# A change to a kernel

A Trainium2 kernel in raw Bass. Each change is traced through the code before it is run; then its result is given, and at the end why.

## The inputs

The reference program's inputs, by name, type and shape:

~~~text
x: float32 [8, 256, 128]
ctx_1024: float32 [8, 512, 128]
mask_SxS2_bk1: bool [256, 512]
L0_attn_Wq: float32 [128, 128]
L0_attn_bq: float32 [128]
L0_attn_Wk: float32 [128, 128]
L0_attn_bk: float32 [128]
L0_attn_Wv: float32 [128, 128]
L0_attn_bv: float32 [128]
L0_attn_Wo: float32 [128, 128]
L0_attn_bo: float32 [128]
L0_xattn_q_w: float32 [128, 128]
L0_xattn_q_b: float32 [128]
L0_xattn_k_w: float32 [128, 128]
L0_xattn_k_b: float32 [128]
L0_xattn_v_w: float32 [128, 128]
L0_xattn_v_b: float32 [128]
L0_xattn_o_w: float32 [128, 128]
L0_xattn_o_b: float32 [128]
L0_ffn_Wg: float32 [128, 8]
L0_ffn_bg: float32 [8]
L0_ffn_We: float32 [8, 128, 128]
L0_ffn_be: float32 [8, 128]
L1_attn_w_in: float32 [384, 128]
L1_attn_b_in: float32 [384]
L1_attn_w_out: float32 [128, 128]
L1_attn_b_out: float32 [128]
L1_xattn_Wq: float32 [128, 128]
L1_xattn_Wk: float32 [128, 128]
L1_xattn_Wv: float32 [128, 128]
L1_xattn_Wo: float32 [128, 128]
L1_xattn_lambda_param: float32 []
L1_xattn_ln1_g: float32 [128]
L1_xattn_ln1_b: float32 [128]
L1_xattn_ln2_g: float32 [128]
L1_xattn_ln2_b: float32 [128]
L1_xattn_ffn_w1: float32 [128, 512]
L1_xattn_ffn_b1: float32 [512]
L1_xattn_ffn_w2: float32 [512, 128]
L1_xattn_ffn_b2: float32 [128]
L1_ffn_w_up: float32 [512, 128]
L1_ffn_w_down: float32 [128, 512]
~~~

## The kernel

This version passes the check below. Parts that the changes do not touch are left out, as marked.

~~~python
from contextlib import ExitStack
from dataclasses import dataclass, field
from functools import partial
import numpy as np
import concourse.bass as bass
from concourse import mybir
F32 = mybir.dt.float32
BF16 = mybir.dt.bfloat16
U8 = mybir.dt.uint8
ALU = mybir.AluOpType
ACT = mybir.ActivationFunctionType
AX = mybir.AxisListType
P = 128
B, S, D, SK = 8, 256, 128, 512
TQ, TK = S // P, SK // P
NE, FF = 8, 512
FC = FF // P
PARTS = 3
Q_OF = (0, 0, 0, 1, 2, 1)
K_OF = (1, 2, 0, 0, 0, 1)
# ... lines 21 to 26 stand in the diff
HEADS = (16, 16, 16, 8)
HD = tuple(D // h for h in HEADS)
KEYS = (S, SK, S, SK)
GROUPS = tuple(h // 4 for h in HEADS)
SCALE = (1.0, 8 ** -0.5, 8 ** -0.5, 16 ** -0.5)
MAX_UNITS = (0, 8, 4, 8)
EXP_UNITS = (2, 8, 4, 8)
V_AT = ((8, 17), (8, 17), (8, 17), (0,))
PROBS, QUAD, AHEAD = 8, 4, 2
# ... lines 36 to 42 stand in the diff
SEEN = 0.05
LEAVES = dict(pe=0.17, act=0.11, dve=0.08, pool=0.06, sp=0.0)
# ... lines 45 to 57 stand in the diff
    "pool": [("values 0", 4.1, (), 0.0), ("forms", 4.6, (), 0.0), ("values 1", 2.3, (), 0.0), ("window", 3.7, (), 0.0), ("values 2", 2.3, (), 0.0)]
            + [(f"ternary {i}", TERNARY_US[i % 5], ("alpha",), 0.0) for i in range(TERNARY)],
    "act": [("masks", 2.0, (), 13.0), ("lambda", 0.2, (), ROWS_LAND), ("magnitudes", 1.25, (), 16.0)],
    "dve": [("keys 0", 3.9, (), 3.0), ("queries 0", 1.8, (), 0.0), ("own", 0.3, ("forms",), 0.0), ("keys 1", 2.3, (), 0.0), ("queries 1", 1.8, (), 0.0),
# ... lines 62 to 71 left out
def take_steps(p):
# ... lines 73 to 76 left out
    if p == 0:
        steps += [("dve", "relu", 0.45, ("q kept",)), ("dve", "values", 1.09, ("v", "relu")), ("pe", "keys", 0.33, ("values",)),
                  ("act", "part 0", 0.71, ("values",)), ("pool", "qf", 0.3, ("values",)), ("act", "keys kept", 0.27, ("keys",)),
                  ("pool", "k parts", 1.96, ("part 0", "keys")), ("dve", "q parts", 1.9, ("part 0", "qf")), ("pe", "kv", 1.03, ("keys kept",)),
                  ("dve", "kv kept", 0.68, ("kv",)), ("sp", "spread 0", 0.95, ("part 0",)), ("sp", "spread 1", 2.25, ("q parts", "k parts"))]
# ... lines 82 to 93 left out
EXPERT_STEPS = norm_steps(" 1", ("updated",)) + [
    ("pe", "logits", 0.51, ("turned kept 1",)), ("dve", "logits kept", 0.4, ("logits",)), ("act", "gate exp", 0.6, ("logits kept",)),
    ("dve", "gating", 2.84, ("gate exp",)), ("pe", "gates", 0.38, ("gating",)), ("act", "gates kept", 0.37, ("gates",)),
    ("pe", "gate bias", 0.8, ("gates kept",)), ("dve", "gate bias kept", 0.5, ("gate bias",))]
for _i in range(4):
    EXPERT_STEPS += [("pe", f"expert {_i}", 1.03, (f"expert {_i - 1} kept" if _i else "gate bias kept",)), ("dve", f"expert {_i} kept", 1.6, (f"expert {_i}",))]
END_STEPS = [("dve", "stats 1", 1.55, ("updated",)), ("pool", "root 1", 1.18, ("stats 1",)), ("dve", "rows 1", 0.61, ("root 1",)),
             ("pool", "ffn bias", 0.75, ("rows 1",)), ("pe", "turned 1", 0.44, ("rows 1",)), ("act", "turned kept 1", 0.37, ("turned 1",)),
             ("pe", "ffn 0", 1.06, ("turned kept 1",)), ("act", "ffn 0 kept", 0.84, ("ffn 0",)), ("pe", "ffn 1", 1.06, ("ffn 0 kept",)),
             ("act", "ffn 1 kept", 0.84, ("ffn 1",)), ("pe", "ffn out", 1.96, ("ffn 1 kept",)), ("dve", "sum", 0.5, ("ffn out", "ffn bias")),
# ... lines 104 to 107 left out
             ("pe", "down", 1.96, ("gelu",)), ("pool", "fold", 2.8, ("square",)), ("pe", "squares", 0.6, ("fold",)), ("dve", "square sums", 0.2, ("squares", "down")),
             ("pool", "root 4", 1.76, ("square sums",)), ("dve", "last", 0.61, ("root 4",)), ("sp", "out", 0.45, ("last",))]
STEPS = {"to0": take_steps(0), "to1": CTX_STEPS + finish_steps(0) + take_steps(1), "to2": finish_steps(1) + EXPERT_STEPS + take_steps(2),
         "to3": CTX_STEPS + finish_steps(2) + take_steps(3), "end": finish_steps(3) + END_STEPS}
# ... lines 112 to 118 stand in the diff
    b: int
    slot: int = -1
    wide: int = -1
    out: int = -1
    stacked: float = 1e9
    maxima: int = 0
    last_max: list = field(default_factory=lambda: [1e9] * 4)
    nm: list = field(default_factory=lambda: [1e9] * 4)
# ... lines 127 to 141 left out
class Event:
    kind: str
    core: object = None
    g: int = 0
    i: int = 0
    n: int = 0
    run: object = None
    made: float = 0.0
    turn: int = 0
    first: bool = False
    last: bool = False
def plan():
    never = 1e9
    free = dict(pe=2.0, act=3.5, dve=2.0, pool=2.4, sp=6.5)
    made, to_make = {}, {e: list(PRELUDE.get(e, ())) for e in ENGINES}
    order = {e: [] for e in ENGINES}
    runs = []
    lane_free = [0.0] * LANES
    ctx_landed = [*CTX_LAND] + [never] * (B - CTXS)
    todo = [("to0", b, 0.0, None) for b in range(B)]
    slot_free, wide_free, out_free, query_free = [0.0] * SLOTS, [0.0] * WIDES, [0.0] * OUTS, [0.0] * QN
    query_of, query_before = {}, {}
    query_run = [None] * QN
    stacked, max_cores, exp_cores = [], [], []
    of = {name: {e: [s for s in steps if s[0] == e] for e in ENGINES} for name, steps in STEPS.items()}
    bank_used = []
    turn_of, row_landed = {}, []
    max_queue, nm_queue, turn_queue, row_queue = [], [], [], []
# ... lines 170 to 175 stand in the diff
    def take(frees):
        i = frees.index(min(frees))
        frees[i] = never
        return i
    def chain_ready(run, step, t):
        _, name, _, needs = step
        last = run.last
        if any(run.at.get(n, never) > t for n in needs):
# ... lines 184 to 188 left out
        if run.name == "end" and name == "turned 1" and made.get(f"ternary {TERNARY - 1}", never) > t:
# ... lines 190 to 194 left out
        if name == "outputs":
            return run.old.kept <= t and (run.name not in ("to1", "to3") or run.at.get("ctx kept", never) <= t)
        if name == "values":
            slot = run.new.slot if run.new.slot >= 0 else slot_free.index(min(slot_free))
            return slot_free[slot] <= t and made.get(f"values {slot}", never) <= t
# ... lines 200 to 210 left out
    while done < B:
        assert t < 3000, "the plan does not end"
        for l in range(LANES):
            if lane_free[l] <= t and (not by_lane[l] or FREES_LANE[by_lane[l][-1].name] in by_lane[l][-1].at):
                begun = len({r.b for r in runs}) - sum(r.name == "end" for r in runs)
                found = [c for c in todo if c[2] <= t and (c[0] != "to0" or begun < ACTIVE)]
                if found:
                    c = min(found, key=lambda c: c[1] + LATER.get((c[0], c[1]), 0))
                    todo.remove(c)
                    name, b, _, old = c
# ... lines 221 to 226 left out
        if max_core is None or max_core.maxima == MAX_UNITS[max_core.p] * GROUPS[max_core.p]:
            found = [c for c in stacked if c.p and c.stacked <= t and c not in max_cores]
# ... lines 229 to 231 left out
        if exp_core is None or exp_next == EXP_UNITS[exp_core.p] * GROUPS[exp_core.p]:
            found = [c for c in stacked if c not in exp_cores and (c.stacked if c.p == 0 else c.rows[0]) <= t]
            if found and ready:
                exp_core = min(found, key=lambda c: max_cores.index(c) if c.p else c.b)
                exp_cores.append(exp_core)
                exp_next = 0
        for e in ENGINES:
            if free[e] > t:
                continue
            found = []
            for l in range(LANES):
# ... lines 243 to 245 left out
                if at_run[e][l] < len(by_lane[l]):
                    run = by_lane[l][at_run[e][l]]
                    step = of[run.name][e][at_step[e][l]]
                    if chain_ready(run, step, t):
                        found.append((RANK["chain on TensorE" if e == "pe" else "chain"] + URGENT.get((run.name, run.b), 0), run.b + CHAIN_OF.index(run.name) + LATER.get((run.name, run.b), 0), "chain", run, step))
            if e == "pe":
                n = len(bank_used)
                bank = n < 2 or bank_used[n - 2] <= t
                if bank and turn_queue and turn_queue[0].core.nm[turn_queue[0].g] <= t:
                    found.append((RANK["turn"], 0, "turn", None, turn_queue[0]))
                elif bank and max_core and max_core.maxima < MAX_UNITS[max_core.p] * GROUPS[max_core.p]:
                    found.append((RANK["max"], 0, "max", None, None))
                u = len(exp_made)
                if exp_core and exp_next < EXP_UNITS[exp_core.p] * GROUPS[exp_core.p]:
                    g = exp_next // EXP_UNITS[exp_core.p]
                    if (u < 2 or exp_made[u - 2] <= t) and (exp_core.p == 0 or exp_core.rows[g] <= t):
# ... lines 262 to 268 stand in the diff
                if (x.core.p > 0) == (e == "act") and x.made <= t and (x.n < PROBS or x.n - PROBS < len(av_done) and av_done[x.n - PROBS] <= t):
                    found.append((RANK["exp"], 0, "exp", None, x))
            if e == "act" and keep_queue:
                k = keep_queue[0]
                if k.made <= t and (k.core.out >= 0 or min(out_free) <= t):
                    found.append((RANK["keep"], 0, "keep", None, k))
            if e == "dve" and max_queue:
                x = max_queue[0]
                if x.made <= t and (x.kind == "max" or turn_of[x] < MROWS or row_landed[turn_of[x] - MROWS] <= t):
# ... lines 278 to 283 stand in the diff
                name, us, _, _ = to_make[e].pop(0)
                order[e].append((t, Event(name)))
                free[e] = t + us
                made[name] = free[e] + SEEN
                continue
            if not found:
                continue
            _, _, kind, run, what = min(found, key=lambda f: f[:2])
            if kind == "chain":
                _, name, us, _ = what
                at_step[e][run.lane] += 1
                order[e].append((t, Event(name, run=run)))
                end = t + us
                busy = t + us - LEAVES[e]
                run.at[name] = end + SEEN
# ... lines 299 to 301 left out
                elif name == "rows" and run.name == "to3":
                    q = take(query_free)
                    query_of[run.b], query_before[run.b], query_run[q] = q, query_run[q], run
                elif name == "outputs":
                    out_free[run.old.out] = end + SEEN
                elif "spread" in name:
                    run.spread = max(run.spread, end + SPREAD_LANDS)
                    run.at[name] = end + SPREAD_LANDS
                elif name == "next ctx" and run.b + CTXS < B:
# ... lines 311 to 325 left out
            elif kind in ("max", "turn") and e == "pe":
                if kind == "turn":
                    ev = turn_queue.pop(0)
                    us = TURN_PE
                    turn_of[ev] = len(turn_of)
                else:
                    core, j = max_core, max_core.maxima
                    ev = Event("max", core, j // MAX_UNITS[core.p], j % MAX_UNITS[core.p])
                    core.maxima += 1
                    us = MAX_PE[core.p]
                    if ev.i == MAX_UNITS[core.p] - 1:
                        nm_queue.append(Event("nm", core, ev.g))
                        turn_queue.append(Event("turn", core, ev.g))
                ev.n = len(bank_used)
                bank_used.append(never)
                order[e].append((t, ev))
                free[e] = t + us - LEAVES[e]
                ev.made = t + us + SEEN
                max_queue.append(ev)
            elif kind == "max":
                ev = max_queue.pop(0)
                us = MAX_DVE[ev.core.p] if ev.kind == "max" else TURN_DVE
                order[e].append((t, ev))
                free[e] = t + us - LEAVES[e]
                bank_used[ev.n] = t + us + SEEN
                if ev.kind == "turn":
                    row = Event("row", ev.core, ev.g, 0, ev.n)
                    row.made = t + us + SEEN
                    row_queue.append(row)
                elif ev.i == MAX_UNITS[ev.core.p] - 1:
                    ev.core.last_max[ev.g] = t + us + SEEN
            elif kind == "nm":
                ev = nm_queue.pop(0)
                ev.n = next(x.n for _, x in order["dve"] if x.kind == "max" and x.core is ev.core and x.g == ev.g and x.i == MAX_UNITS[ev.core.p] - 1)
# ... lines 360 to 365 stand in the diff
                free[e] = t + ROW_SP[ev.core.p]
                ev.core.rows[ev.g] = free[e] + ROW_LANDS
                row_landed.append(free[e] + ROW_LANDS)
            elif kind == "exp" and e == "pe":
                core, j, u = exp_core, exp_next, len(exp_made)
                ev = Event("exp", core, j // EXP_UNITS[core.p], j % EXP_UNITS[core.p], u)
# ... lines 372 to 378 stand in the diff
                if exp_next == EXP_UNITS[core.p] * GROUPS[core.p] - EARLY:
                    todo.append((CHAIN_OF[core.p + 1], core.b, t, core))
                elif EXP_UNITS[core.p] * GROUPS[core.p] <= EARLY and exp_next == 1:
                    todo.append((CHAIN_OF[core.p + 1], core.b, t, core))
                if u % QUAD == QUAD - 1:
                    a = Event("av", core, j // QUAD, 0, u // QUAD)
                    a.first, a.last = j == QUAD - 1, exp_next == EXP_UNITS[core.p] * GROUPS[core.p]
                    a.turn = len(exp_cores) - 1
                    av_queue.append(a)
            elif kind == "exp":
                ev = exp_queue.pop(0)
                order[e].append((t, ev))
# ... lines 391 to 396 stand in the diff
                us = AV_SWITCH + QUAD * AV_PE[ev.core.p]
                free[e] = t + us - LEAVES[e]
                av_end = t + us + SEEN
                av_done += [av_end - (QUAD - 1 - (j | (ev.core.p == 0))) * AV_PE[ev.core.p] for j in range(QUAD)]
                if ev.last:
                    k = Event("keep", ev.core, 0, 0, ev.turn)
# ... lines 403 to 407 left out
            elif kind == "keep":
                ev = keep_queue.pop(0)
# ... lines 410 to 412 left out
                order[e].append((t, ev))
                free[e] = t + KEEP_ACT - LEAVES[e]
                keep_done.append(t + KEEP_ACT + SEEN)
                ev.core.kept = t + KEEP_ACT + SEEN
# ... lines 417 to 422 left out
    return order, runs, exp_cores, query_of, query_before, slot_users, wide_users, out_users
ORDER, RUNS, EXP_CORES, QUERY_OF, QUERY_BEFORE, SLOT_USERS, WIDE_USERS, OUT_USERS = plan()
MADE_BY, MADE = [], []
for _, _e in ORDER["pe"]:
    if _e.kind == "exp":
        MADE_BY.append(int(_e.core.p > 0))
        MADE.append(sum(b == MADE_BY[-1] for b in MADE_BY))
UNITS_TO, PHASES_TO = {}, {}
_u = 0
for _i, _c in enumerate(EXP_CORES):
    _u += EXP_UNITS[_c.p] * GROUPS[_c.p]
    UNITS_TO[_c], PHASES_TO[_c] = _u, _i + 1
# ... lines 435 to 440 stand in the diff
SLOT_BEFORE, WIDE_BEFORE, OUT_BEFORE, STACK_TO = {}, {}, {}, {}
for _before, _users in ((SLOT_BEFORE, SLOT_USERS), (WIDE_BEFORE, WIDE_USERS), (OUT_BEFORE, OUT_USERS)):
    for _cores in _users:
        for _i, _c in enumerate(_cores):
            _before[_c] = _cores[_i - 1] if _i else None
for _cores in SLOT_USERS:
    for _i, _c in enumerate(_cores):
# ... lines 448 to 456 left out
FILLS = {name: [what for e, what, _, _ in steps if e == "pe"] for name, steps in STEPS.items()}
# ... lines 458 to 488 left out
def in_plan(engine, prelude, unit, chain_steps):
    begun = {}
    for _, e in ORDER[engine]:
        if e.run is None and e.core is None:
            prelude[e.kind]()
        elif e.run is None:
            unit[e.kind](e)
        else:
            if e.run not in begun:
                steps = chain_steps(e.run)
                begun[e.run] = steps, next(steps)
            steps, name = begun[e.run]
            assert name == e.kind, (engine, name, e.kind)
            begun[e.run] = steps, next(steps, None)
def decoder(nc, x, ctxT, maskq, maskk, weights, columns, rows_in, experts_bias, out):
    with ExitStack() as ctx:
        def sb(name, shape, dt=F32):
            return ctx.enter_context(nc.sbuf_tensor(name, shape, dt))
        def psum(name, shape, dt=F32):
            return ctx.enter_context(nc.psum_tensor(name, shape, dt))
        def sem(name):
            return ctx.enter_context(nc.semaphore(name))
        def sems(n, *names):
            return [[sem(f"{name}_{i}") for i in range(n)] for name in names]
        def sbs(n, name, shape, dt=F32):
            return [sb(f"{name}{i}", shape, dt) for i in range(n)]
        W = sb("W", [P, W_TOTAL])
        col = sb("col", [P, C_TOTAL])
        rows = sb("rows", [P, R_TOTAL])
        ebias = sb("ebias", [NE, D])
        ident = sb("ident", [P, P])
        identb = sb("identb", [P, P], BF16)
        tri = sb("tri", [P, P])
        own = sb("own", [P, 16])
        first = sb("first", [P, NE, NE])
        maskq_add = sb("maskq_add", [P, TQ, SK], BF16)
# ... lines 525 to 530 stand in the diff
        alpha = sb("alpha", [P, 2])
        ones_col = sb("ones_col", [P, 1])
        own_max = sb("own_max", [P, 8])
        X = sbs(B, "X", [P, TQ, D])
        QP = sbs(SLOTS, "QP", [P, 16, S], BF16)
        QW = sbs(WIDES, "QW", [P, 8, S], BF16)
        KS = sbs(SLOTS, "KS", [P, 8, SK], BF16)
        V = sbs(SLOTS, "V", [P, TK, 16, VW])
        KV = sbs(SLOTS, "KV", [P, 16, VW])
        qf = sbs(SLOTS, "qf", [P, P])
        mx = sbs(SLOTS, "mx", [P, TQ, 16])
        nmr = sbs(SLOTS, "nmr", [P, TQ, 16])
        nm = sbs(SLOTS, "nm", [P, TQ, 16, PARTS], BF16)
        mrow = sbs(MROWS, "mrow", [MAX_ROWS, S], BF16)
        OT = sbs(OUTS, "OT", [P, 2, S])
        qn = sbs(QN, "qn", [P, TQ, D])
        cT = sbs(CTXS, "cT", [P, SK])
        xs = sbs(LANES, "xs", [P, FC * S])
        scratch = sbs(LANES, "scratch", [P, PARTS * (S + SK)], BF16)
        hn = sbs(LANES, "hn", [P, TQ, D])
        hT = sbs(LANES, "hT", [P, S])
        An = sbs(LANES, "An", [P, TQ, D])
        stats = sbs(LANES, "stats", [P, TQ, 6])
        mv = sbs(LANES, "mv", [P, TQ, 2])
        rstd = sbs(LANES, "rstd", [P, TQ])
        nshift = sbs(LANES, "nshift", [P, TQ])
# ... lines 557 to 566 left out
        junk = sb("junk", [P, 2, SK], BF16)
        probs = sb("probs", [P, PROBS, FF])
        warm = sb("warm", [P, TQ])
# ... lines 570 to 576 left out
        maskq8 = probs[:, 0, :].bitcast(U8)[:, 0:TQ * SK].rearrange("p (t k) -> p t k", t=TQ)
        maskk8 = probs[:, 1, :].bitcast(U8)[:, 0:TK * S].rearrange("p (t q) -> p t q", t=TK)
        head_of = probs[:, 2, 0:P].rearrange("p (a h) -> p a h", a=8)
        zeros = probs[:, 3, :].bitcast(BF16)[:, 0:ZROWS * S].rearrange("p (c t) -> p c t", c=ZROWS)
        ones = probs[:, 2, P:2 * P]
        bounce = [nc.dram_tensor(f"bounce{l}", (NPROD + ZROWS, P, S + SK), BF16, kind="Internal").ap() for l in range(LANES)]
        mb = psum("mb", [P, 2, 512])
        eb = psum("eb", [P, 2, 512])
        ob = psum("ob", [P, OB, 512])
        side = psum("side", [P, LANES, 512])
        w_in = [sem(f"w_in{i}") for i in range(len(W_LOADS) - 1)]
        const_in, ctx_in, ebias_in, masks_in, zero_rows, x_out = sem("const_in"), sem("ctx_in"), sem("ebias_in"), sem("masks_in"), sem("zero_rows"), sem("x_out")
        pool_const, forms_ready, window_ready, masks_ready, own_ready = (
            sem("pool_const"), sem("forms_ready"), sem("window_ready"), sem("masks_ready"), sem("own_ready"))
        rows_landed, lambda_exp, magnitudes, magnitude_sums, alpha_ready, ternary_ready = (
            sem("rows_landed"), sem("lambda_exp"), sem("magnitudes"), sem("magnitude_sums"), sem("alpha_ready"), sem("ternary_ready"))
# ... lines 593 to 599 stand in the diff
        stack_in, = sems(SLOTS, "stack_in")
        mrow_in, = sems(MROWS, "mrow_in")
        lane_free, q_spread, k_spread = sems(LANES, "lane_free", "q_spread", "k_spread")
        filled, = sems(LANES, "filled")
        ln_stats, ln_rstd, ln_shift, ln_rows, hT_ready = sems(LANES, "ln_stats", "ln_rstd", "ln_shift", "ln_rows", "hT_ready")
        ctx_kept, q_kept, q_part, k_part = sems(LANES, "ctx_kept", "q_kept", "q_part", "k_part")
        xs_act, xs_ready, qf_ready, kTM_ready = sems(LANES, "xs_act", "xs_ready", "qf_ready", "kTM_ready")
        an_ready, at_ready = sems(LANES, "an_ready", "at_ready")
        gexp_in, gexp_out, gate_ready, gateT_ready, experts_used = sems(LANES, "gexp_in", "gexp_out", "gate_ready", "gateT_ready", "experts_used")
        ffn_kept, acc_biased, sq_ready, rms_sum, rms_root = sems(LANES, "ffn_kept", "acc_biased", "sq_ready", "rms_sum", "rms_root")
# ... lines 610 to 612 left out
        def row(name):
# ... lines 614 to 616 left out
        def q_of(core, h, n=1):
            return QW[core.wide][0:WIDE_ROWS, h:h + n] if core.p == 3 else QP[core.slot][:, h:h + n]
        def k_of(core, h, lo, n):
            return KS[core.slot][0:WIDE_ROWS, h, lo:lo + n] if core.p == 3 else KS[core.slot][:, h // 2, lo:lo + n]
# ... lines 621 to 624 left out
        def slot_emptied(eng, run):
            old = SLOT_BEFORE[run.new]
            if old:
                eng.wait_ge(av_done, UNITS_TO[old])
        class Chain:
            def __init__(self, eng, sem_):
                self.eng, self.sem, self.n = eng, sem_, 0
            def done(self, ins):
                self.n += 1
                ins.then_inc(self.sem, 1)
            def wait(self):
                self.eng.wait_ge(self.sem, self.n)
            def link(self, ins, plain=False):
                self.done(ins)
                self.wait()
                if plain:
                    wait_alone(self.eng)
        block = ctx.enter_context(nc.Block())
        @block.sync
        def _(sp):
# ... lines 645 to 653 left out
            sp.dma_start(rows[:], rows_in.to_broadcast([P, R_TOTAL])).then_inc(rows_landed, 16)
# ... lines 655 to 658 left out
            sp.dma_start(maskk8, maskk.rearrange("(t p) q -> p t q", p=P)).then_inc(masks_in, 16)
            def load_ctx(b):
                sp.dma_start(cT[b % CTXS][:], ctxT[b:b + 1].rearrange("o p t -> p (o t)")).then_inc(ctx_late[b - CTXS] if b >= CTXS else ctx_in, 16)
# ... lines 662 to 669 left out
            def spread(l, part, of, lo, n, landed):
# ... lines 671 to 673 left out
                sp.dma_start(dst, parts[l][:, part, lo:lo + n].unsqueeze(1).to_broadcast([P, len(at), n])).then_inc(landed[l], 16)
# ... lines 675 to 692 left out
            def chain_steps(run):
# ... lines 694 to 705 left out
                sp.wait_ge(zero_rows, 16 * LANES)
# ... lines 707 to 733 left out
                if p == 3 and WIDE_BEFORE[core]:
                    sp.wait_ge(av_done, UNITS_TO[WIDE_BEFORE[core]])
# ... lines 736 to 746 left out
            def row_of_maxima(e):
# ... lines 748 to 756 left out
                else:
                    for r in range(2):
                        at = 64 * r + HALF_ROWS
                        sp.dma_start(QP[core.slot][at:at + MAX_ROWS, 4 * g + r:4 * g + 4:2, :],
                                     row_[:].unsqueeze(1).to_broadcast([MAX_ROWS, 2, S])).then_inc(mrow_in[ring], 16)
# ... lines 762 to 764 left out
        def _(pool):
            chain = Chain(pool, pool_step)
            link, done = chain.link, chain.done
            G = nc.gpsimd
            def select(out_, op, fill, pattern, mult):
                link(G.affine_select(out=out_, in_=out_, compare_op=op, fill=fill, base=0, pattern=pattern, channel_multiplier=mult))
            def select_box(out_, pattern, base):
                link(G.affine_select(out=out_, in_=out_, compare_op=ALU.is_ge, fill=0.0, base=base, pattern=pattern, channel_multiplier=1))
                link(G.affine_select(out=out_, in_=out_, compare_op=ALU.is_gt, fill=0.0, base=PARTS - base,
                                     pattern=[[-a_, n_] for a_, n_ in pattern], channel_multiplier=-1))
            for i, v_ in enumerate((-0.5, 0.5, -1.0, RMS_EPS)):
# ... lines 776 to 779 left out
            select(ident[:], ALU.not_equal, 1.0, [[-1, P]], 1)
# ... lines 781 to 785 left out
            def forms():
                for t_, v_ in ((identb[:], 0.0), (tri[:], 1.0), (head_of, 0.0), (first[:], 1.0), (ones_col[:], 1.0)):
                    done(G.memset(t_, v_))
                link(G.memset(ones, 1.0))
                select(tri[:], ALU.is_ge, 0.0, [[1, P]], -1)
                select(head_of, ALU.not_equal, 1.0, [[-16, 8], [-1, 16]], 1)
                select(identb[:], ALU.not_equal, 1.0, [[-1, P]], 1)
                select(first[:], ALU.is_gt, 0.0, [[1, NE], [-1, NE]], 0)
                G.memset(ssum[0][:], 0.0).then_inc(forms_ready, 1)
            def window():
                done(G.memset(winq_add[:], 0.0))
# ... lines 797 to 804 stand in the diff
                for j, at in enumerate(V_AT[0]):
                    ins = G.memset(V[i][:, :, 8 * j:8 * j + 8, at + 8:at + 9], 1.0)
                ins.then_inc(values_init, 1)
            def ternary(i):
# ... lines 809 to 813 left out
                elif step == 1:
                    link(G.tensor_scalar(under, weight, -1.0, alpha[:, n:n + 1], ALU.mult, ALU.is_gt))
                elif step == 2:
                    link(G.tensor_tensor(over, over, under, ALU.subtract))
                elif step == 3:
# ... lines 819 to 858 left out
            def bias(run, p):
# ... lines 860 to 865 left out
                G.tensor_tensor(X[b][:], X[b][:], row(f"o{p}").unsqueeze(1).to_broadcast([P, TQ, D]), ALU.add).then_inc(x_biased[b], 1)
            def chain_steps(run):
# ... lines 868 to 883 left out
                else:
                    yield "biased"
                    pool.wait_ge(x_updated[b], 4)
                    G.tensor_tensor(X[b][:], X[b][:], row("ln2_b").unsqueeze(1).to_broadcast([P, TQ, D]), ALU.add).then_inc(x_biased[b], 1)
# ... lines 888 to 891 left out
                    G.tensor_tensor(An[l][:], qn_of[b][:], row("ffn2").unsqueeze(1).to_broadcast([P, TQ, D]), ALU.add).then_inc(acc_biased[l], 1)
# ... lines 893 to 912 left out
            def minus_maxima(e):
# ... lines 914 to 917 left out
                n = [nm[slot][:, :, 4 * g:4 * g + 4, a] for a in range(PARTS)]
                done(G.tensor_scalar(n[0], m, -1.0, None, ALU.mult))
                link(G.tensor_scalar(r, m, -1.0, None, ALU.mult))
                link(G.tensor_tensor(r, r, n[0], ALU.subtract))
                link(G.tensor_copy(n[1], r))
                G.tensor_tensor(n[2], r, n[1], ALU.subtract).then_inc(nm_ready, 1)
            prelude = {"forms": forms, "window": window}
            prelude.update({f"values {i}": partial(clear_values, i) for i in range(SLOTS)})
            prelude.update({f"ternary {i}": partial(ternary, i) for i in range(TERNARY)})
            in_plan("pool", prelude, {"nm": minus_maxima}, chain_steps)
        @block.tensor
        def _(pe):
            pe.wait_ge(pool_const, 1)
            def turn(run, k, src):
                l = run.lane
                pe.wait_ge(ln_rows[l], N_TURNS(run) + k)
# ... lines 934 to 936 left out
            def take(run, p, k):
# ... lines 938 to 940 left out
                turn(run, k, qn_of[run.b] if p == 3 else hn[l])
# ... lines 942 to 949 left out
                src = cT[run.b % CTXS] if KEYS[p] == SK else hT[l]
# ... lines 951 to 960 left out
            def finish(run, p):
# ... lines 962 to 964 left out
                pe.wait_ge(out_kept, OB + PHASES_TO[run.old])
# ... lines 966 to 1022 left out
            def chain_steps(run):
# ... lines 1024 to 1028 left out
                if name in ("to1", "to3"):
                    yield "ctx"
                    if run.b < CTXS:
                        pe.wait_ge(ctx_in, 16 * CTXS)
                    else:
                        pe.wait_ge(ctx_late[run.b - CTXS], 16)
                    nc.tensor.matmul(side[:, l, :], w(f"k{PHASE_OF[name]}"), cT[run.b % CTXS][:], start=True, stop=True).then_inc(filled[l], 1)
# ... lines 1036 to 1077 left out
            def scores_for_maxima(e):
# ... lines 1079 to 1083 left out
                if core.p == 2:
                    h = 4 * g + i
                    nc.tensor.matmul(bank[:, 0:P], q_of(core, h)[:, 0, 0:P], k_of(core, h, 0, P), start=True, stop=True)
                    ins = nc.tensor.matmul(bank[:, P:3 * P], q_of(core, h)[:, 0, P:2 * P], k_of(core, h, 0, S), start=True, stop=True)
                else:
                    h, t = 4 * g + i // 2, i % 2
                    ins = nc.tensor.matmul(bank, q_of(core, h)[:, 0, t * P:(t + 1) * P], k_of(core, h, 0, SK), start=True, stop=True)
                ins.then_inc(max_scores, 1)
            def scores(e):
# ... lines 1093 to 1096 left out
                if p and i == 0:
                    n = TURN_N[core, g]
                    pe.wait_ge(mrow_in[n % MROWS], MROW_TO[n])
                if u >= 2:
                    pe.wait_ge(probs_by[MADE_BY[u - 2]], MADE[u - 2])
                bank = eb[:, u % 2, :]
                kt = i // 2
                h = 4 * g + 2 * (i % 2)
                if p == 0:
                    for t in range(TQ):
                        ins = nc.tensor.matmul(bank.rearrange("p (j t q) -> p j t q", j=2, t=TQ)[:, :, t, :], k_of(core, h, t * P, P),
                                               q_of(core, h, 2)[:, :, t * P:(t + 1) * P], start=True, stop=True)
# ... lines 1109 to 1121 stand in the diff
                ins.then_inc(exp_scores, 1)
            def values(core, g, i, u):
                p = core.p
                turn_ = PHASES_TO[core] - 1
                bank = ob[:, turn_ % OB, (g % 2) * S:(g % 2 + 1) * S]
                first_, end = g == 0, g >= GROUPS[p] - 2
                pr = probs[:, u % PROBS, :]
                kt = i // 2
                heads = (2 * (i % 2), 2 * (i % 2) + 1)
                if g == 0 and i == 0:
                    pe.wait_ge(out_kept, turn_ + 1)
                n = (S, P)[kt] if p == 2 else S
                last = 1 if p == 2 else TK - 1
                for j in heads:
                    ins = nc.tensor.matmul(bank[32 * j:32 * j + 32, S - n:S], v_of(core, kt, 4 * g + j), pr[:, (j % 2) * n:(j % 2 + 1) * n],
                                           start=(first_ and kt == 0), stop=(end and kt == last), skip_group_check=True)
                ins.then_inc(av_done, 1)
            def first_values(core, g, u):
                turn_ = PHASES_TO[core] - 1
                bank = ob[:, turn_ % OB, (g % 2) * S:(g % 2 + 1) * S]
                end = g >= GROUPS[0] - 2
                if g == 0:
                    pe.wait_ge(out_kept, turn_ + 1)
                for t in range(TQ):
                    for j in range(4):
                        at = ((j % 2) * TQ + t) * P
                        nc.tensor.matmul(bank[32 * j:32 * j + 32, t * P:(t + 1) * P], v_of(core, t, 4 * g + j), probs[:, (u + j // 2) % PROBS, at:at + P],
                                         start=(g == 0 and t == 0), stop=(end and t == 0), skip_group_check=True)
                for j in range(4):
                    ins = nc.tensor.matmul(bank[32 * j:32 * j + 32, P:2 * P], KV[core.slot][:, 4 * g + j, :], qf[core.slot][:],
                                           start=False, stop=end, skip_group_check=True)
                ins.then_inc(av_done, 2)
            def value_sums(e):
                core, u = e.core, QUAD * e.n
# ... lines 1156 to 1161 stand in the diff
                    return
                for j in range(QUAD):
                    g, i = divmod(QUAD * e.g + j, EXP_UNITS[core.p])
# ... lines 1165 to 1169 left out
            def ready():
                pe.wait_ge(masks_ready, 1)
                pe.wait_ge(window_ready, 1)
            in_plan("pe", {"magnitude sums": sum_magnitudes, "ready": ready},
                    {"max": scores_for_maxima, "turn": turn_maxima, "exp": scores, "av": value_sums}, chain_steps)
        @block.scalar
        def _(act):
# ... lines 1177 to 1182 left out
            def norm(run, k, src, dst):
                l = run.lane
                act.wait_ge(ln_shift[l], N_SHIFTS(run) + k)
                for t in range(TQ):
                    ins = nc.scalar.activation(dst[:, t, :], src[:, t, :], ACT.Identity, bias=nshift[l][:, t:t + 1], scale=rstd[l][:, t:t + 1])
# ... lines 1188 to 1226 left out
            def ctx_keys(run, p):
# ... lines 1228 to 1230 left out
                nc.scalar.activation(xs[l][:, S:S + SK], side[:, l, :], ACT.Identity, bias=c("zero") if p == 3 else c(f"k{p}")).then_inc(ctx_kept[l], 1)
# ... lines 1232 to 1238 left out
            def chain_steps(run):
# ... lines 1240 to 1291 left out
            def exponentials(e):
                core, u = e.core, e.n
                act.wait_ge(exp_scores, u + 1)
                if u < PROBS:
                    act.wait_ge(zero_rows, 16 * LANES)
                    act.wait_ge(own_ready, 1)
                    act.wait_ge(magnitude_sums, 1)
                else:
                    act.wait_ge(av_done, u - PROBS + 1)
                n = 2 * P if core.p == 2 and e.i >= 2 else FF
                nc.scalar.activation(probs[:, u % PROBS, 0:n], eb[:, u % 2, 0:n], ACT.Exp, scale=SCALE[core.p]).then_inc(probs_by[1], 1)
            def keep_outputs(e):
                core = e.core
                act.wait_ge(av_done, UNITS_TO[core])
                last = OLD_RUN[OUT_BEFORE[core]] if OUT_BEFORE[core] else None
                if last:
                    act.wait_ge(filled[last.lane], fill(last, "outputs"))
                nc.scalar.copy(OT[core.out][:].rearrange("p g q -> p (g q)"), ob[:, e.n % OB, :]).then_inc(out_kept, 1)
# ... lines 1310 to 1315 stand in the diff
                nc.scalar.activation(keep[:], row("lambda"), ACT.Exp).then_inc(lambda_exp, 1)
            def magnitudes_():
                act.wait_ge(w_in[3], 16)
                for i in range(2):
                    ins = nc.scalar.activation(tern[:, i, :], w(("up", "down")[i]), ACT.Abs, accum_out=absum[:, i:i + 1])
                ins.then_inc(magnitudes, 1)
            in_plan("act", {"masks": masks, "lambda": lambda_, "magnitudes": magnitudes_}, {"exp": exponentials, "keep": keep_outputs}, chain_steps)
        @block.vector
        def _(dve):
            chain = Chain(dve, dve_step)
            link, done = chain.link, chain.done
            V_ = nc.vector
            dve.wait_ge(pool_const, 2)
            def clear_keys(i):
                V_.tensor_copy(KS[i][:], own_max[:].unsqueeze(2).to_broadcast([P, 8, SK]))
# ... lines 1331 to 1336 left out
            def alpha_():
                dve.wait_ge(lambda_exp, 1)
                link(V_.tensor_scalar(keep[:], keep[:], 1.0, None, ALU.add))
                link(V_.reciprocal(keep[:], keep[:]))
# ... lines 1341 to 1344 left out
                for i in range(OB):
                    V_.memset(junk[:, 0, 3 + i:4 + i], 0.0).then_inc(out_kept, 1)
# ... lines 1347 to 1361 left out
            def values(run, p):
# ... lines 1363 to 1369 left out
                for j, at in enumerate(V_AT[p]):
# ... lines 1371 to 1374 left out
                    else:
                        bias = row(f"v{p}").rearrange("p (h d) -> p h d", d=hd)[:, h, :]
# ... lines 1377 to 1379 left out
            def take(run, p, k):
# ... lines 1381 to 1385 left out
                if p == 0:
# ... lines 1387 to 1399 left out
                    V_.tensor_tensor(KV[slot][:], side[:, l, :].rearrange("p (h e) -> p h e", h=16),
                                     own[:].unsqueeze(2).to_broadcast([P, 16, VW]), ALU.mult).then_inc(lane_free[l], 1)
# ... lines 1402 to 1452 left out
            def experts(run):
# ... lines 1454 to 1486 left out
                V_.tensor_tensor(gate[l][:], gate[l][:], grec[l][:].unsqueeze(2).to_broadcast([P, TQ, NE]), ALU.mult).then_inc(gate_ready[l], 1)
                yield "gate bias kept"
                dve.wait_ge(filled[l], fill(run, "gate bias"))
# ... lines 1490 to 1508 left out
            def chain_steps(run):
# ... lines 1510 to 1517 left out
                elif name == "to2":
# ... lines 1519 to 1521 left out
                else:
# ... lines 1523 to 1525 left out
                    yield from norm_affine(run, 1, acc, hn[l], "ln1_g", q, lambda t: row("ln1_b"))
                    normed.pop().then_inc(ln_rows[l], 1)
# ... lines 1528 to 1533 left out
                    link(normed.pop())
                    stats_of(run, X[b])
                    yield "square sums"
                    dve.wait_ge(filled[l], fill(run, "squares"))
                    V_.tensor_scalar(ssum[l][:], bank[:, S:S + TQ], 1.0 / FF, None, ALU.mult).then_inc(rms_sum[l], 1)
                    yield "last"
                    dve.wait_ge(rms_root[l], n + 1)
# ... lines 1541 to 1546 stand in the diff
                bank = mb[:, e.n % 2, :]
                dve.wait_ge(max_scores, e.n + 1)
                if e.kind == "turn":
                    n = TURN_N[core, g]
                    if n >= MROWS:
                        dve.wait_ge(mrow_in[n % MROWS], MROW_TO[n - MROWS])
                    V_.tensor_copy(mrow[n % MROWS][:], bank.bitcast(BF16)[0:MAX_ROWS, 0:S]).then_inc(max_used, 1)
# ... lines 1554 to 1558 left out
                elif core.p == 2:
# ... lines 1560 to 1567 left out
            def masked_products(e):
                u = e.n
                dve.wait_ge(exp_scores, u + 1)
                if u == 0:
                    dve.wait_ge(zero_rows, 16 * LANES)
                    dve.wait_ge(masks_ready, 1)
                if u >= PROBS:
                    dve.wait_ge(av_done, u - PROBS + 1)
                V_.tensor_tensor(probs[:, u % PROBS, :].rearrange("p (j q) -> p j q", j=4), eb[:, u % 2, :].rearrange("p (j q) -> p j q", j=4),
                                 tri[:].unsqueeze(1).to_broadcast([P, 4, P]), ALU.mult).then_inc(probs_by[0], 1)
# ... lines 1578 to 1584 stand in the diff
def kernel(**a):
    import concourse.bacc as bacc
    from concourse.bass_utils import run_bass_kernel_spmd
# ... lines 1588 to 1636 left out
~~~

## The check

Each version is built for the chip and then run in the instruction-level simulator with its race detector on. The run must end, and the outputs must be finite and agree with the reference within bounds. A version can fail by a data race, a semaphore race, a deadlock, NaN or inf, wrong values, a read of memory that it has not written, or a refusal by the build. The simulator fills memory that was never written with NaN and refuses most reads of bytes that still belong to an earlier tile.

## Change 1, to the kernel above

~~~diff
--- before.py
+++ after.py
@@ -21,6 +21,7 @@
 NPROD = len(Q_OF)
 NEG_MAX = -1.0e30
 NEG_EXP = -3.0e38
+CAP = 3.0e38
 LN_EPS, DEN_EPS, RMS_EPS = 1e-5, 1e-6, 1e-8
 VW = 32
 ZROWS = 2
@@ -36,7 +37,7 @@
 MAX_ROWS = 4 * PARTS
 HALF_ROWS = NPROD * 8
 WIDE_ROWS = 64 + HALF_ROWS
-LANES, SLOTS, WIDES, OUTS, OB, QN, MROWS, CTXS = 3, 3, 2, 3, 1, 3, 4, 6
+LANES, SLOTS, WIDES, OUTS, OB, QN, MROWS, CTXS = 3, 3, 2, 3, 1, 3, 4, 5
 CHAIN_OF = ("to0", "to1", "to2", "to3", "end")
 PHASE_OF = {"to0": 0, "to1": 1, "to2": 2, "to3": 3}
 ENGINES = ("pe", "act", "dve", "pool", "sp")
@@ -45,13 +46,14 @@
 MAX_PE, MAX_DVE = (0, 0.38, 0.33, 0.38), (0, 0.70, 0.64, 0.69)
 EXP_PE, EXP_BY = (0.39, 0.60, 0.60, 0.39), (0.69, 0.60, 0.60, 0.60)
 SHORT_PE, SHORT_BY = 0.38, 0.38
+CAPPED, CAP_DVE = ((1, 0), (1, 4), (2, 0)), 0.62
 AV_PE, AV_SWITCH = (0.33, 0.245, 0.193, 0.245), 0.19
 NM_POOL, TURN_PE, TURN_DVE, KEEP_ACT = 1.28, 0.37, 0.28, 0.59
 ROW_SP, ROW_LANDS, SPREAD_LANDS = (0, 1.65, 1.65, 2.82), 2.0, 2.0
 STACK_LANDS, K_LANDS = (5.2, 7.6, 5.2, 5.5), 6.9
 ACTIVE, EARLY = 4, 12
 X_LAND, W_LANDS, ROWS_LAND = (3.2, 5.6, 7.5, 17.0, 17.7, 18.4, 19.1, 19.8), 5.2, 10.5
-CTX_LAND, CTX_LANDS = (20.5, 21.2, 21.9, 22.6, 23.3, 24.0), 6.0
+CTX_LAND, CTX_LANDS = (20.5, 21.2, 21.9, 22.6, 23.3), 6.0
 TERNARY = 10
 TERNARY_US = (2.2, 2.3, 1.35, 1.35, 1.4)
 PRELUDE = {
@@ -112,7 +114,7 @@
 FREES_LANE = {"to0": "kv kept", "to1": "values", "to2": "values", "to3": "values", "end": "last"}
 FIRST_OF_BUFFERS = ("ctx kept", "q kept", "gating", "gates kept", "ffn 0 kept")
 URGENT, LATER, AFTER = {}, {}, {}
-RANK = {"turn": -1, "nm": 0, "row": -1, "chain": 0, "keep": 0.5, "chain on TensorE": 1.5, "max": 2, "exp": 3, "av": 4}
+RANK = {"turn": -1, "nm": 0, "row": -1, "chain": 0, "keep": 0.5, "chain on TensorE": 1.5, "cap": 1, "max": 2, "exp": 3, "av": 4}
 @dataclass(eq=False)
 class Core:
     p: int
@@ -170,6 +172,7 @@
     exp_made, av_done, keep_done = [], [], []
     slot_users, wide_users, out_users = [[] for _ in range(SLOTS)], [[] for _ in range(WIDES)], [[] for _ in range(OUTS)]
     exp_queue, av_queue, keep_queue = [], [], []
+    cap_queue, capped = [], {}
     max_core = exp_core = None
     exp_next = 0
     done = 0
@@ -262,7 +265,7 @@
                         found.append((RANK["exp"], 0, "exp", None, None))
                 if av_queue:
                     a = av_queue[0]
-                    if exp_made[QUAD * a.n + QUAD - 1] <= t and (not a.first or a.turn < OB or (a.turn - OB < len(keep_done) and keep_done[a.turn - OB] <= t)):
+                    if exp_made[QUAD * a.n + QUAD - 1] <= t and (a.core.p in (0, 3) or capped.get(QUAD * a.n, never) <= t) and (not a.first or a.turn < OB or (a.turn - OB < len(keep_done) and keep_done[a.turn - OB] <= t)):
                         found.append((RANK["av"], 0, "av", None, a))
             if e in ("act", "dve") and exp_queue:
                 x = exp_queue[0]
@@ -278,6 +281,8 @@
                     found.append((RANK["max"], 0, "max", None, x))
             if e == "pool" and nm_queue and nm_queue[0].core.last_max[nm_queue[0].g] <= t:
                 found.append((RANK["nm"], 0, "nm", None, nm_queue[0]))
+            if e == "dve" and cap_queue and exp_made[cap_queue[0].n] <= t:
+                found.append((RANK["cap"], 0, "cap", None, cap_queue[0]))
             if e == "sp" and row_queue and row_queue[0].made <= t:
                 found.append((RANK["row"], 0, "row", None, row_queue[0]))
             if not found and to_make[e] and to_make[e][0][3] <= t and all(made.get(n, never) <= t for n in to_make[e][0][2]):
@@ -360,6 +365,11 @@
                 order[e].append((t, ev))
                 free[e] = t + NM_POOL - LEAVES[e]
                 ev.core.nm[ev.g] = t + NM_POOL + SEEN
+            elif kind == "cap":
+                ev = cap_queue.pop(0)
+                order[e].append((t, ev))
+                free[e] = t + CAP_DVE - LEAVES[e]
+                capped[ev.n] = t + CAP_DVE + SEEN
             elif kind == "row":
                 ev = row_queue.pop(0)
                 order[e].append((t, ev))
@@ -372,7 +382,7 @@
                 exp_next += 1
                 exp_made.append(never)
                 order[e].append((t, ev))
-                us = SHORT_PE if core.p == 2 and ev.i >= 2 else EXP_PE[core.p]
+                us = SHORT_PE if core.p == 2 and ev.i >= 2 or (core.p, ev.i) in CAPPED else EXP_PE[core.p]
                 free[e] = t + us - LEAVES[e]
                 ev.made = t + us + SEEN
                 exp_queue.append(ev)
@@ -391,6 +401,8 @@
                 us = SHORT_BY if ev.core.p == 2 and ev.i >= 2 else EXP_BY[ev.core.p]
                 free[e] = t + us - LEAVES[e]
                 exp_made[ev.n] = t + us + SEEN
+                if (ev.core.p, ev.i) in CAPPED:
+                    cap_queue.append(Event("cap", ev.core, ev.g, ev.i, ev.n))
             elif kind == "av":
                 ev = av_queue.pop(0)
                 order[e].append((t, ev))
@@ -435,6 +447,7 @@
 TURNS = [e for _, e in ORDER["pe"] if e.kind == "turn"]
 TURN_N = {(e.core, e.g): i for i, e in enumerate(TURNS)}
 NM_N = {(e.core, e.g): i for i, e in enumerate([e for _, e in ORDER["pool"] if e.kind == "nm"])}
+CAP_TO = {e.n: i + 1 for i, e in enumerate([e for _, e in ORDER["dve"] if e.kind == "cap"])}
 MROW_DMAS = (0, 2, 2, 4)
 MROW_TO = [16 * sum(MROW_DMAS[e.core.p] for e in TURNS[n % MROWS:n + 1:MROWS]) for n in range(len(TURNS))]
 STACK_DMAS = (4, 4, 4, 5)
@@ -525,6 +538,8 @@
         maskk_add = sb("maskk_add", [P, TK, S], BF16)
         winq_add = sb("winq_add", [P, 3, P], BF16)
         wink_add = sb("wink_add", [P, 2, P], BF16)
+        mask_cap = sb("mask_cap", [P, 2, S], BF16)
+        window_cap = sb("window_cap", [P, 2, P], BF16)
         constant = sb("constant", [P, 4, TQ])
         keep = sb("keep", [P, 1])
         absum = sb("absum", [P, 2])
@@ -593,7 +608,7 @@
         slot_init, values_init = sem("slot_init"), sem("values_init")
         dve_step, pool_step = sem("dve_step"), sem("pool_step")
         max_scores, max_used, nm_ready = sem("max_scores"), sem("max_used"), sem("nm_ready")
-        exp_scores, av_done, out_kept = sem("exp_scores"), sem("av_done"), sem("out_kept")
+        exp_scores, capped, av_done, out_kept = sem("exp_scores"), sem("capped"), sem("av_done"), sem("out_kept")
         probs_by = (sem("probs_by_dve"), sem("probs_by_act"))
         x_in, x_biased, x_updated = sems(B, "x_in", "x_biased", "x_updated")
         ctx_late, = sems(B - CTXS, "ctx_late")
@@ -797,8 +812,10 @@
                 link(G.memset(wink_add[:], 0.0))
                 for i, sign in ((0, -1), (1, 1), (2, -1)):
                     select(winq_add[:, i, :], ALU.is_ge, NEG_MAX, [[sign, P]], -sign)
+                link(G.memset(window_cap[:], CAP))
                 for i, sign in ((0, 1), (1, -1)):
                     select(wink_add[:, i, :], ALU.is_ge, NEG_MAX, [[sign, P]], -sign)
+                    select(window_cap[:, i, :], ALU.is_ge, 0.0, [[sign, P]], -sign)
                 G.memset(ssum[1][:], 0.0).then_inc(window_ready, 1)
             def clear_values(i):
                 link(G.memset(V[i][:], 0.0))
@@ -1109,13 +1126,15 @@
                 elif p == 2:
                     n = (S, P)[kt]
                     part = bank[:, 0:2 * n].rearrange("p (j q) -> p j q", j=2)
-                    nc.tensor.matmul(part, identb[:], wink_add[:].rearrange("p a q -> p (a q)")[:, 0:n].unsqueeze(1).to_broadcast([P, 2, n]),
-                                     start=True, stop=False, skip_group_check=True)
-                    ins = nc.tensor.matmul(part, k_of(core, h, kt * P, P), q_of(core, h, 2)[:, :, S - n:S], start=False, stop=True, skip_group_check=True)
+                    if i:
+                        nc.tensor.matmul(part, identb[:], wink_add[:].rearrange("p a q -> p (a q)")[:, 0:n].unsqueeze(1).to_broadcast([P, 2, n]),
+                                         start=True, stop=False, skip_group_check=True)
+                    ins = nc.tensor.matmul(part, k_of(core, h, kt * P, P), q_of(core, h, 2)[:, :, S - n:S], start=(i == 0), stop=True, skip_group_check=True)
                 elif p == 1:
                     part = bank.rearrange("p (j q) -> p j q", j=2)
-                    nc.tensor.matmul(part, identb[:], maskk_add[:, kt:kt + 1, :].to_broadcast([P, 2, S]), start=True, stop=False, skip_group_check=True)
-                    ins = nc.tensor.matmul(part, k_of(core, h, kt * P, P), q_of(core, h, 2), start=False, stop=True, skip_group_check=True)
+                    if i % 4:
+                        nc.tensor.matmul(part, identb[:], maskk_add[:, kt:kt + 1, :].to_broadcast([P, 2, S]), start=True, stop=False, skip_group_check=True)
+                    ins = nc.tensor.matmul(part, k_of(core, h, kt * P, P), q_of(core, h, 2), start=(i % 4 == 0), stop=True, skip_group_check=True)
                 else:
                     for j in range(2):
                         ins = nc.tensor.matmul(bank[:, j * S:(j + 1) * S], k_of(core, h + j, kt * P, P), q_of(core, h + j)[:, 0, :], start=True, stop=True)
@@ -1156,6 +1175,8 @@
                 if e.g == 0:
                     pe.wait_ge(lane_free[core.run.lane], N_RUNS(core.run) + 1)
                 pe.wait_ge(probs_by[MADE_BY[u + QUAD - 1]], MADE[u + QUAD - 1])
+                if core.p in (1, 2):
+                    pe.wait_ge(capped, CAP_TO[u])
                 if core.p == 0:
                     for g in range(QUAD // 2):
                         first_values(core, e.g * QUAD // 2 + g, u + 2 * g)
@@ -1310,6 +1331,7 @@
             def masks():
                 act.wait_ge(masks_in, 2 * 16)
                 nc.scalar.activation(maskq_add[:], maskq8, ACT.Copy, scale=NEG_MAX)
+                nc.scalar.activation(mask_cap[:], maskk8[:, 0::2, :], ACT.Copy, bias=CAP, scale=-CAP)
                 nc.scalar.activation(maskk_add[:], maskk8, ACT.Copy, scale=NEG_EXP).then_inc(masks_ready, 1)
             def lambda_():
                 act.wait_ge(rows_landed, 16)
@@ -1541,6 +1563,15 @@
                     for t in range(TQ):
                         ins = V_.scalar_tensor_tensor(X[b][:, t, :], bank[:, t * D:(t + 1) * D], rms[l][:, t:t + 1], X[b][:, t, :], ALU.mult, ALU.add)
                     ins.then_inc(lane_free[l], 1)
+            def capped_probs(e):
+                dve.wait_ge(probs_by[1], MADE[e.n])
+                if e.core.p == 1:
+                    dve.wait_ge(masks_ready, 1)
+                    cap = mask_cap[:, e.i // 4:e.i // 4 + 1, :].to_broadcast([P, 2, S])
+                else:
+                    cap = window_cap[:].rearrange("p a q -> p (a q)").unsqueeze(1).to_broadcast([P, 2, S])
+                pr = probs[:, e.n % PROBS, :].rearrange("p (j q) -> p j q", j=2)
+                V_.tensor_tensor(pr, pr, cap, ALU.min).then_inc(capped, 1)
             def maxima(e):
                 core, g, i = e.core, e.g, e.i
                 slot = core.slot
@@ -1578,7 +1609,7 @@
             prelude = {"own": own_heads, "alpha": alpha_}
             prelude.update({f"keys {i}": partial(clear_keys, i) for i in range(SLOTS)})
             prelude.update({f"queries {i}": partial(clear_queries, i) for i in range(SLOTS)})
-            in_plan("dve", prelude, {"max": maxima, "turn": maxima, "exp": masked_products}, chain_steps)
+            in_plan("dve", prelude, {"cap": capped_probs, "max": maxima, "turn": maxima, "exp": masked_products}, chain_steps)
 def in_order(w, heads):
     w = w.reshape(heads, D // heads, -1)
     return w.transpose(1, 0, 2).reshape(D, -1)
~~~

### Trace

1. Hunks in order.
 - Constant `CAP = 3.0e38`; `CTXS` 6→5, which touches the `cT` buffers, `ctx_in` and `ctx_late`.
 - `CAPPED`, `CAP_DVE`; `CTX_LAND` loses one entry.
 - `RANK["cap"]`; `cap_queue` and `capped` in the plan; a gate on "av"; a "cap" candidate and handler on dve; a shorter PE time; a cap queued after each exp in `CAPPED`.
 - `CAP_TO`, indexed by unit.
 - SBUF `mask_cap` [P,2,S] and `window_cap` [P,2,P], both BF16; semaphore `capped`.
 - Pool `window` fills `window_cap`.
 - PE `scores` drops the mask matmul for p=2, i=0 and for p=1, i%4=0.
 - PE `value_sums` waits on `capped`.
 - ACT `masks` fills `mask_cap`.
 - DVE `capped_probs` does an in-place min on `probs`, registered under "cap".

2. Space. `mask_cap` adds 2*256*2 = 1024 bytes per partition and `window_cap` 2*128*2 = 512. One `cT` fewer frees 512*4 = 2048. The net is 512 bytes less, so SBUF cannot overflow through this change. Semaphores grow by two (`capped`, one more `ctx_late`). The printed declarations come to about 155, with a few lines left out, against the 256 on the core, of which some are reserved.

3. Context buffers. `ctx_landed = [*CTX_LAND] + [never] * (B - CTXS)` has 5+3 = 8 entries. `ctx_late` has 3 semaphores. Batch 4 waits `ctx_in` at 16*5 = 80; batch 5 waits `ctx_late[0]`, batch 7 `ctx_late[2]`. Indices fit. Buffer reuse is `cT[b % CTXS]`: batch 5 overwrites batch 0's tile.
 Can that load overtake a read by batch 0, or be waited for too early? The plan gives "next ctx" a case of its own when `run.b + CTXS < B`, and the load order and its wait are in lines left out. The step is written in terms of `CTXS`, and with `ACTIVE = 4` batch 5 starts only after at least two earlier batches have ended. No printed line holds a literal 6.

4. Which units are capped. Core unit totals are 2*4 = 8, 8*4 = 32, 4*4 = 16 and 8*2 = 16, all multiples of QUAD = 4. Thus every core starts at u%4 = 0.
 For p=1 a group has i = 0..7, so its quads start at i=0 and i=4; for p=2 the quad starts at i=0. Each quad of p=1 or p=2 therefore holds exactly one capped unit, its first, u = `QUAD * e.n`. `CAP_TO[u]` and `capped.get(QUAD * a.n, never)` use that same u, so no KeyError and no missing entry arises.

5. Does the mask removed from PE match the cap? In `scores`, `kt = i // 2`: i=0 gives kt=0, i=4 gives kt=2. `mask_cap` comes from `maskk8[:, 0::2, :]`, key tiles 0 and 2, and is read at `e.i // 4`, which is 0 and 1. These agree.
 For p=2, i=0, kt=0 and n=S=256. `wink_add` selected with signs 1 and -1 on its two halves, and `window_cap` is selected by the same loop with the same signs, fill 0.0 in place of NEG_MAX. Units i=1, 2, 3 keep the mask matmul. The set of capped units equals the set of units without it.

6. PSUM flags. Without the mask matmul the product is the only one into `part`, with `start=(i == 0)` or `start=(i % 4 == 0)`, true exactly there. By the Trainium skill's PSUM page, a matmul with `first_mm` clears the written bits and overwrites; here the first matmul of the group does. For other i, start is False after the mask matmul's start=True. `part` covers the whole 512 columns for these units, so ACT's read of FF columns sees only written data.

7. Values of the caps. `activation(..., ACT.Copy, bias=CAP, scale=-CAP)`: mask 0 gives 3e38, mask 1 gives -3e38+3e38 = 0 exactly in fp32. 3.0e38 is below bf16's maximum near 3.39e38, so it stays finite. Scale and bias may be immediates per the Trainium skill's ScalarE page.
 Unmasked probabilities are near or below 1, since the row maximum is subtracted through the `mrow` rows in Q, so min leaves them. A masked score is no longer suppressed before the exponential. Could it exceed the unmasked maximum by enough to overflow? As arithmetic alone, an inf would become min(inf, 0) = 0 before the matmul reads it, and no NaN comes out of a min of inf with 0. An ordinary masked score exceeds the maximum by tens at most, unless a row is fully masked, which the printed lines do not show.

8. Writers and readiness. `mask_cap` is written on ACT between `maskq_add` and `maskk_add`, and only the last carries `masks_ready`. ACT is strict FIFO by the Trainium skill, the same engine and ordered behind it, and DVE waits `masks_ready` for p=1. The read of `maskk8` in `probs[:,1]` also precedes that increment, and `masked_products` at u=0 waits it before `probs` is reused.
 For `window_cap`, DVE has no direct wait on `window_ready`. Is the read ordered? Each `select` is `link`ed, so Pool waits for its completion; the later memset increments `window_ready`; PE `ready` waits it. The exp cores start in the plan only under `if found and ready`, then `exp_scores`→ACT→`probs_by[1]`→DVE. The chain is closed transitively.

9. Ring of `probs`. Take the first p=1 unit after a p=0 core, u=8 if that core is second in `EXP_CORES`: ACT waits `av_done` at 1 (u-8+1), writes slot 0 and increments `probs_by[1]` to 1. DVE waits `MADE[8]`, the count of ACT units up to 8, and writes slot 0 in place, `capped` = 1. PE `value_sums` waits `probs_by` for u+3 and `capped` at `CAP_TO[8]` = 1, then reads. ACT's next write of slot 0, u=16, waits `av_done` ≥ 9, which follows PE's read, which follows the cap.
 In the middle and at the end the same counts hold, since `capped` is incremented only by DVE in the order that `CAP_TO` counts. A semaphore race does not appear.

10. DVE operand legality. `pr` is [P,2,256] fp32 in SBUF; `cap` is bf16 [P,2,256] by broadcast, for p=1 from [P,1,S] and for p=2 from [P,256] unsqueezed. All start at partition 0, so the different-quadrant hazard does not arise. Exact in-place elementwise overlap is safe. The neighbours on DVE touch other tiles or other ring slots.

11. Deadlock. The plan puts a cap in DVE's order only once `exp_made[...] <= t`, and an av in PE's only once `capped` ≤ t. Every new wait points to an earlier instruction in a common time order, so no cycle can form. `unit` has "cap" in `in_plan("dve", ...)`, and `Event("cap", core, g, i, n)` fills n with u. The cap kind falls in its own branch, and the searches of `order["dve"]` filter on "max".

12. Weighing. The riskiest access is DVE's in-place min on a `probs` slot between ACT's write and PE's read, closed by `pe.wait_ge(capped, CAP_TO[u])` together with ACT's `av_done` wait. What remains is the unseen reload of `cT` with five buffers and an inf from a strongly masked score, neither supported by a printed line. The forecast is a pass.

Verdict before the run: it passes the check (chance of passing: 82 in 100).

### Result

The version passed the check.

## Why change 1 passed

A near version was refused by the build:

~~~text
AssertionError: tensor_tensor on nc.gpsimd: min with in0 dt.float32, in1 dt.bfloat16 and out dt.float32 has no Pool-engine datapath: with a floating-point out the Pool engine runs only pow, or add, subtract and mult on floating-point inputs (neuron-cc: NCC_IBIR766 "the Pool engine only supports pow/add/subtract/mult for float TensorTensor", or NCC_IXCG966 / NCC_IXCG083 when in0 is a 32- or 64-bit integer); use nc.vector.tensor_tensor
  line 779, in decoder: @block.gpsimd
  line 953, in _: in_plan("pool", prelude, {"nm": minus_maxima, "cap": capped_probs}, chain_steps)
  line 508, in in_plan: unit[e.kind](e)
[cut]
~~~

From that version to this one (the hunks that bear on the fault; 3 others are left out):

~~~diff
--- before.py
+++ after.py
@@ -282,5 +282,5 @@
             if e == "pool" and nm_queue and nm_queue[0].core.last_max[nm_queue[0].g] <= t:
                 found.append((RANK["nm"], 0, "nm", None, nm_queue[0]))
-            if e == "pool" and cap_queue and exp_made[cap_queue[0].n] <= t:
+            if e == "dve" and cap_queue and exp_made[cap_queue[0].n] <= t:
                 found.append((RANK["cap"], 0, "cap", None, cap_queue[0]))
             if e == "sp" and row_queue and row_queue[0].made <= t:
@@ -448,5 +448,5 @@
 TURN_N = {(e.core, e.g): i for i, e in enumerate(TURNS)}
 NM_N = {(e.core, e.g): i for i, e in enumerate([e for _, e in ORDER["pool"] if e.kind == "nm"])}
-CAP_TO = {e.n: i + 1 for i, e in enumerate([e for _, e in ORDER["pool"] if e.kind == "cap"])}
+CAP_TO = {e.n: i + 1 for i, e in enumerate([e for _, e in ORDER["dve"] if e.kind == "cap"])}
 MROW_DMAS = (0, 2, 2, 4)
 MROW_TO = [16 * sum(MROW_DMAS[e.core.p] for e in TURNS[n % MROWS:n + 1:MROWS]) for n in range(len(TURNS))]
@@ -939,17 +939,8 @@
                 link(G.tensor_copy(n[1], r))
                 G.tensor_tensor(n[2], r, n[1], ALU.subtract).then_inc(nm_ready, 1)
-            def capped_probs(e):
-                pool.wait_ge(probs_by[1], MADE[e.n])
-                if e.core.p == 1:
-                    pool.wait_ge(masks_ready, 1)
-                    cap = mask_cap[:, e.i // 4:e.i // 4 + 1, :].to_broadcast([P, 2, S])
-                else:
-                    cap = window_cap[:].rearrange("p a q -> p (a q)").unsqueeze(1).to_broadcast([P, 2, S])
-                pr = probs[:, e.n % PROBS, :].rearrange("p (j q) -> p j q", j=2)
-                G.tensor_tensor(pr, pr, cap, ALU.min).then_inc(capped, 1)
             prelude = {"forms": forms, "window": window}
             prelude.update({f"values {i}": partial(clear_values, i) for i in range(SLOTS)})
             prelude.update({f"ternary {i}": partial(ternary, i) for i in range(TERNARY)})
-            in_plan("pool", prelude, {"nm": minus_maxima, "cap": capped_probs}, chain_steps)
+            in_plan("pool", prelude, {"nm": minus_maxima}, chain_steps)
         @block.tensor
         def _(pe):
@@ -1573,4 +1564,13 @@
                         ins = V_.scalar_tensor_tensor(X[b][:, t, :], bank[:, t * D:(t + 1) * D], rms[l][:, t:t + 1], X[b][:, t, :], ALU.mult, ALU.add)
                     ins.then_inc(lane_free[l], 1)
+            def capped_probs(e):
+                dve.wait_ge(probs_by[1], MADE[e.n])
+                if e.core.p == 1:
+                    dve.wait_ge(masks_ready, 1)
+                    cap = mask_cap[:, e.i // 4:e.i // 4 + 1, :].to_broadcast([P, 2, S])
+                else:
+                    cap = window_cap[:].rearrange("p a q -> p (a q)").unsqueeze(1).to_broadcast([P, 2, S])
+                pr = probs[:, e.n % PROBS, :].rearrange("p (j q) -> p j q", j=2)
+                V_.tensor_tensor(pr, pr, cap, ALU.min).then_inc(capped, 1)
             def maxima(e):
                 core, g, i = e.core, e.g, e.i
@@ -1610,5 +1610,5 @@
             prelude.update({f"keys {i}": partial(clear_keys, i) for i in range(SLOTS)})
             prelude.update({f"queries {i}": partial(clear_queries, i) for i in range(SLOTS)})
-            in_plan("dve", prelude, {"max": maxima, "turn": maxima, "exp": masked_products}, chain_steps)
+            in_plan("dve", prelude, {"cap": capped_probs, "max": maxima, "turn": maxima, "exp": masked_products}, chain_steps)
 def in_order(w, heads):
     w = w.reshape(heads, D // heads, -1)
~~~

The place easiest to get wrong is the engine that runs the cap, `V_.tensor_tensor(pr, pr, cap, ALU.min)`: in-place fp32 with a bf16 second input and an fp32 out. The near version issued the same call as `G.tensor_tensor(...)` in the Pool block. The build refused it: "min with in0 dt.float32, in1 dt.bfloat16 and out dt.float32 has no Pool-engine datapath". The deciding rule is the message's own: with a floating-point out, Pool's `tensor_tensor` runs only pow, add, subtract and mult. The skill pages call Pool the slower choice for elementwise work. `V_` is `nc.vector`, and the cap is registered there as `"cap": capped_probs`. The plan moved with it, to `e == "dve"` and `ORDER["dve"]`, so `CAP_TO` counts the queue that increments `capped`.

Ordering holds too. DVE waits `probs_by[1]` at `MADE[e.n]`. PE waits `capped` at `CAP_TO[u]` before reading, and ACT waits `av_done` at `u - PROBS + 1` before refilling the slot. Each p=1 or p=2 quad holds exactly one capped unit, its first, so `CAP_TO[u]` always exists. A chip run is not run.

The trace in hindsight. The forecast was right. Steps 4 and 9 decided it: one cap per quad, and a closed wait chain on the slot. Step 10 checks dtypes, partitions and overlap but never asks whether the engine has `min`, which is what the near version failed on.

Step 3 is false in two places. "at least two earlier batches have ended": `begun` subtracts runs named "end" already in `runs`, so two end runs need only have begun. "No printed line holds a literal 6": `[P, TQ, 6]` does, though not for contexts.

Step 3's `cT` reload and step 8's meaning of `ready` rest on left-out lines. Step 7's "tens at most" is a guess. The pass settles these doubts for the simulated inputs only.

To carry over. When an elementwise step is placed on an engine, check that engine's allowed operations for the exact dtypes: a floating-point `tensor_tensor` with `min` builds on `nc.vector` here, while Pool accepts only pow, add, subtract and mult.
